# A change to a kernel

A Trainium2 kernel in raw Bass. Each change is traced through the code before it is run; then its result is given, and at the end why.

## The inputs

The reference program's inputs, by name, type and shape:

~~~text
L0_attn_a_x: float32 [4, 1024, 128]
L0_attn_a_v_w: float32 [128, 128]
L0_attn_a_v_b: float32 [128]
L0_attn_a_out_w: float32 [128, 128]
L0_attn_a_out_b: float32 [128]
L0_attn_a_qmod_w: float32 [128, 16]
L0_attn_a_qmod_b: float32 [16]
L0_attn_a_kmod_w: float32 [128, 16]
L0_attn_a_kmod_b: float32 [16]
L0_attn_a_gate_w: float32 [128, 256]
L0_attn_a_gate_b: float32 [256]
L0_attn_a_mod_w: float32 [128, 128]
L0_attn_a_mod_b: float32 [128]
L0_attn_a_mod_basis: float32 [8, 16, 16]
L0_attn_a_freqs: float32 [16, 16, 8, 2]
L0_attn_a_amps: float32 [16, 16, 8]
L0_attn_a_phases: float32 [16, 16, 8]
L0_attn_a_cq_w: float32 [128, 128]
L0_attn_a_ck_w: float32 [128, 128]
L0_attn_a_ffn_w1: float32 [128, 512]
L0_attn_a_ffn_b1: float32 [512]
L0_attn_a_ffn_w2: float32 [512, 128]
L0_attn_a_ffn_b2: float32 [128]
L0_attn_a_ln1_g: float32 [128]
L0_attn_a_ln1_b: float32 [128]
L0_attn_a_ln2_g: float32 [128]
L0_attn_a_ln2_b: float32 [128]
L0_attn_b_W_qkv: float32 [128, 3072]
L0_attn_b_W_f: float32 [64, 64]
L0_attn_b_b_f: float32 [64]
L0_attn_b_W_out: float32 [1024, 128]
L0_attn_b_b_out: float32 [128]
L0_ffn_gate_w: float32 [8, 128]
L0_ffn_lb_bias: float32 [8]
L0_ffn_w1: float32 [8, 128, 128]
L0_ffn_w2: float32 [8, 128, 128]
L0_ffn_cfc: float32 [128, 128]
L0_ffn_cproj: float32 [128, 128]
L1_attn_a_W_DQ: float32 [128, 32]
L1_attn_a_W_UQ: float32 [32, 128]
L1_attn_a_W_QR: float32 [32, 64]
L1_attn_a_W_DKV: float32 [128, 32]
L1_attn_a_W_UK: float32 [32, 128]
L1_attn_a_W_UV: float32 [32, 128]
L1_attn_a_W_KR: float32 [128, 4]
L1_attn_a_W_O: float32 [128, 128]
L1_attn_b_Wq: float32 [128, 1024]
L1_attn_b_Wkv: float32 [128, 128]
L1_attn_b_Wout: float32 [1024, 128]
L1_attn_b_bout: float32 [128]
L1_attn_b_rel_emb: float32 [32, 16]
L1_ffn_gate_w: float32 [8, 128]
L1_ffn_gate_b: float32 [8]
L1_ffn_rms_w: float32 [8]
L1_ffn_w1: float32 [8, 128, 256]
L1_ffn_b1: float32 [8, 256]
L1_ffn_w2: float32 [8, 256, 128]
L1_ffn_b2: float32 [8, 128]
~~~

## The kernel

This version passes the check below. Parts that the changes do not touch are left out, as marked.

~~~python
import math
from contextlib import ExitStack
import concourse.bass as bass
from concourse import mybir
F32 = mybir.dt.float32
BF16 = mybir.dt.bfloat16
I32 = mybir.dt.int32
ALU = mybir.AluOpType
ACT = mybir.ActivationFunctionType
AX = mybir.AxisListType
BATCH, SEQ, DIM = 4, 1024, 128
TOKENS = BATCH * SEQ
P = 128
GROUP_BLOCKS = 4
GROUP = GROUP_BLOCKS * P
# ... lines 16 to 20 left out
        self.eng, self.sem, self.per_turn, self.base, self.k = eng, sem, per_turn, turn * per_turn, 0
# ... lines 22 to 34 left out
    def sem(name):
        taken.append(nc.alloc_semaphore(f"{tag}_{name}"))
        return taken[-1]
# ... lines 38 to 46 left out
        ins = nc.vector.bn_aggr(S["mv"][:, k, :], S["st"][:, k, :])
# ... lines 48 to 58 left out
        ins = nc.vector.tensor_scalar(out[:, k, :], src(k), S["mv"][:, k, 0:1], S["y"][:, k:k + 1],
                                      ALU.subtract, ALU.mult)
# ... lines 61 to 63 left out
        ins = nc.vector.bn_stats(S["st"][:, k, :], src(k))
# ... lines 65 to 78 left out
    for dst, src in ((C["l0_w1"][:, 0:E, :], D["L0_ffn_w1T"].rearrange("e d h -> d e h")), (C["l0_w1"][:, E, :], D["L0_ffn_cfcT"]),
                     (C["l0_w2"][:, 0:E, :], D["L0_ffn_w2T"].rearrange("e h d -> h e d")), (C["l0_w2"][:, E, :], D["L0_ffn_cprojT"]),
                     (C["l0_gw"][:], D["L0_ffn_gate_wT"]), (C["l0_lb"][:], D["L0_ffn_lb_bias"].broadcast_to([P, E])),
                     (C["l0_rank"][:], D["rank"].broadcast_to([P, E]))):
# ... lines 83 to 85 left out
    for dst, src in ((C["l1_w1"][:], D["L1_ffn_w1"].rearrange("e d h -> d e h")),
                     (C["l1_w2"][:], D["L1_ffn_w2"].rearrange("t p d -> p t d")),
                     (C["l1_b1"][:], D["L1_ffn_b1"]), (C["l1_gw"][:], D["L1_ffn_gate_wT"]),
                     (C["l1_gb"][:], D["L1_ffn_gate_b"].broadcast_to([P, E])), (C["l1_rw"][:], D["L1_ffn_rms_w"].broadcast_to([P, E])),
                     (C["l1_b2"][:], D["L1_ffn_b2"].unsqueeze(0).broadcast_to([P, E, DIM]))):
        sp.dma_start(dst, src).then_inc(C["ffn1_in"], 16)
def l1_ffn(nc, D, x, C, tag, out=None):
# ... lines 93 to 97 left out
        def sb(name, shape, dt=F32):
            return ctx.enter_context(nc.sbuf_tensor(f"{tag}_{name}", shape, dt))
        def pb(name, shape, dt=F32):
            return ctx.enter_context(nc.psum_tensor(f"{tag}_{name}", shape, dt))
        sem = semaphores(nc, ctx, tag)
# ... lines 103 to 221 left out
                    ins = nc.tensor.transpose(pT[:, k * P:(k + 1) * P], xn[:, k, :], C["ident"][:])
# ... lines 223 to 259 left out
def l0_ffn(nc, D, x, C, tag, we_dram, ahead=None):
# ... lines 261 to 263 left out
    N = GROUPS * HT
    with ExitStack() as ctx:
        def sb(name, shape, dt=F32):
            return ctx.enter_context(nc.sbuf_tensor(f"{tag}_{name}", shape, dt))
        def pb(name, shape, dt=F32):
            return ctx.enter_context(nc.psum_tensor(f"{tag}_{name}", shape, dt))
        sem = semaphores(nc, ctx, tag)
# ... lines 271 to 352 left out
            def weigh(g, e):
                n = g * HT + e
                dve.wait_ge(s_ready, n + 1)
                if e == 0:
                    dve.wait_ge(we_in[g % 2], 16 * (g // 2 + 1))
                if n >= RING:
                    dve.wait_ge(hT_used, n - RING + 1)
                nc.vector.tensor_tensor(hT[:, n % RING, :], rT[:, n % RING, :], wB[:, g % 2, e, :], ALU.mult).then_inc(wb_used, 1)
# ... lines 361 to 449 left out
                    ins = nc.tensor.transpose(pT[:, k * P:(k + 1) * P], xn[:, gn % 2, k, :], C["ident"][:])
# ... lines 451 to 463 left out
                    ins = nc.tensor.transpose(pT[0:E, k * P:(k + 1) * P], we[:, k, :], C["ident"][:])
# ... lines 465 to 503 left out
def l0_attn_b(nc, D, x, C, W, tag):
    HEADS, HD = 16, 64
    INNER = HEADS * HD
    PAIRS = HEADS // 2
# ... lines 508 to 510 left out
    with ExitStack() as ctx:
        def sb(name, shape, dt=F32):
            return ctx.enter_context(nc.sbuf_tensor(f"{tag}_{name}", shape, dt))
        def pb(name, shape, dt=F32):
            return ctx.enter_context(nc.psum_tensor(f"{tag}_{name}", shape, dt))
        sem = semaphores(nc, ctx, tag)
# ... lines 517 to 519 left out
        ones, eps = sb("ones", [P, 1]), sb("eps", [P, 1])
# ... lines 521 to 580 left out
        def _(dve):
# ... lines 582 to 601 left out
            def take_key_sums(b):
                dve.wait_ge(ks_done, b + 1)
                for t4 in range(2):
                    for e in range(2):
                        lo = e * HD
# ... lines 607 to 661 left out
        def _(act):
# ... lines 663 to 665 left out
            def key_relu(b, tb, i):
                act.wait_ge(k_raw, b * 2 * TB + 2 * tb + i + 1)
                ks = kr[:, tb % RING, i * GROUP:(i + 1) * GROUP]
# ... lines 669 to 703 left out
        def _(pe):
# ... lines 705 to 712 left out
                    ins = nc.tensor.transpose(pT[:, k * P:(k + 1) * P], xn[:, gn % 2, k, :], C["ident"][:])
# ... lines 714 to 754 left out
            def weigh(b, half):
                pe.wait_ge(ksd_ready, b + 1)
                pe.wait_ge(m_ready, 2 * b + 2)
                pe.wait_ge(q_used, (b * HALVES + half + 1) * PAIRS)
                for t in range(PAIRS):
                    c = 32 * (t % 4)
                    ins = nc.tensor.matmul(pG[half][c:c + 32, :], ksd[:, t, :], qT[:, t, half * GROUP:(half + 1) * GROUP],
                                           start=(t < 4), stop=(t >= 4))
                ins.then_inc(nd_done, 1)
# ... lines 764 to 786 left out
            for h in range(HEADS):
                bank = (pG[0], pG[1], pY, pT)[h // 4]
# ... lines 789 to 831 left out
    for dst, src in ((W["wf"][:], D["L0_attn_b_W_f"]),
                     (W["wqkT"][:], D["L0_attn_b_WqkT"].rearrange("(h d) n -> d h n", d=64)),
                     (W["wvT"][:], D["L0_attn_b_WvT"].rearrange("(h d) n -> d h n", d=64)),
                     (W["wo"][:], D["L0_attn_b_W_out"].rearrange("(h d) n -> d h n", d=64)),
                     (W["bo"][:], D["L0_attn_b_b_out"].broadcast_to([P, DIM])),
                     (W["bf"][:], D["L0_attn_b_b_f2"]),
# ... lines 838 to 843 left out
        src = part[rows, par, p:p + 1, :].broadcast_to([rows.stop - rows.start, n, GROUP]) if repeat else part[rows, par, 0:n, :]
        sp.dma_start(dram[bass.ds(b, 1), pos:pos + n, :, cols].rearrange("o s p t -> p (o s) t"), src).then_inc(sent, 16)
def attention_rows(nc, C, tag, hd, q_stacks, k_stacks, products, table, v_at, out_dram=None, columns=None):
    HEADS = 64
    U = SEQ // P
    BLOCK = [(U // 2 + u) % U for u in range(U)]
    with ExitStack() as ctx:
        def sb(name, shape, dt=F32):
            return ctx.enter_context(nc.sbuf_tensor(f"{tag}_{name}", shape, dt))
        def pb(name, shape, dt=F32):
            return ctx.enter_context(nc.psum_tensor(f"{tag}_{name}", shape, dt))
        sem = semaphores(nc, ctx, tag)
        qs = [sb(f"qs{i}", [s["rows"], 2, SEQ], BF16) for i, s in enumerate(q_stacks)]
        ks = [s["resident"] if "resident" in s else sb(f"ks{i}", [s["rows"], 2, SEQ], BF16) for i, s in enumerate(k_stacks)]
# ... lines 858 to 866 left out
        pS = [pb(f"pS{i}", [P, SEQ]) for i in range(2)]
# ... lines 868 to 871 left out
        const_in, loaded, v_ready = sem("const_in"), [sem("loaded0"), sem("loaded1")], sem("v_ready")
        s_done, m_done, e_done, t_done = sem("s_done"), sem("m_done"), sem("e_done"), sem("t_done")
        x_act, x_dve, pv_done, rd_ready, norm_done, sent = (sem(n) for n in
# ... lines 875 to 884 left out
        per = {e: owner.count(e) for e in ("act", "dve")}
# ... lines 886 to 893 left out
        NL = sum(len(s["loads"](0)) for s in q_stacks + k_stacks if "loads" in s) + 1
# ... lines 895 to 948 left out
        def _(pe):
# ... lines 950 to 955 left out
            def scores(bh, par, u, slot, free=None):
# ... lines 957 to 961 left out
                lo = BLOCK[u] * P
# ... lines 963 to 978 left out
                        ins = nc.tensor.transpose(pX[c % 2][:, a - lo:a - lo + P], sg[:, u % 4, a:a + P], C["ident"][:])
# ... lines 980 to 995 left out
            def weigh(bh, par, u):
                if columns:
                    weigh_columns(bh, par, u)
                    return
                if u == 0:
                    pe.wait_ge(v_ready, bh + 1)
                    pe.wait_ge(norm_done, bh + 1)
                for c, (cu, lo, w) in enumerate(chunks):
                    if cu != u:
                        continue
                    copied(pe, bh, c)
                    for a in range(lo, lo + w, P):
                        ins = nc.tensor.matmul(pO[par][:, BLOCK[u] * hd:(BLOCK[u] + 1) * hd], pT[:, u % 2, a:a + P],
                                               vh[:, par, a // P, :], start=(u == 0 and a == 0),
                                               stop=(a + P == width[u]), skip_group_check=True)
                ins.then_inc(pv_done, 1)
# ... lines 1012 to 1015 left out
            with pe.Fori(0, HEADS // 2) as it:
                for s in range(2 * U):
# ... lines 1018 to 1022 left out
                    h0, u0 = place(s)
                    weigh(it * 2 + h0, h0, u0)
        def copies(eng, name, bh, u, out_sem, copy):
            for c, (cu, lo, w) in enumerate(chunks):
                if cu == u and owner[c] == name:
                    eng.wait_ge(t_done, bh * NC + c + 1)
                    copy(pT[:, u % 2, lo:lo + w], pX[c % 2][:, 0:w]).then_inc(out_sem, 1)
        @block.vector
        def _(dve):
            def add_min(par, u, n):
# ... lines 1033 to 1035 left out
                nc.vector.tensor_tensor_reduce(sg[:, u % 4, 0:w], pS[u % 2][:, 0:w], tab[:, par, SEQ - w:SEQ], 1.0, 3e38,
                                               ALU.add, ALU.min, mn[:, u % 4:u % 4 + 1]).then_inc(m_done, 1)
            def norm(bh, par):
                dve.wait_ge(pv_done, (bh + 1) * U)
# ... lines 1040 to 1043 left out
                nc.vector.tensor_tensor(co[:, :, par, :],
                                        pO[par][:, 0:U * hd].rearrange("p (u d) -> p u d", d=hd),
                                        bcast(rd[:], hd), ALU.mult).then_inc(norm_done, 1)
            if out_dram is not None:
                dve.sem_inc(sent, 16)
            dve.wait_ge(loaded[0], 16 * NL)
# ... lines 1050 to 1052 left out
            with dve.Fori(0, HEADS // 2) as it:
                for s in range(2 * U):
                    n = it * (2 * U) + s
                    h2, u2 = place(s + 2)
                    if u2 == 0:
                        dve.wait_ge(loaded[h2 % 2], (it * 2 + h2 + (2 - h2 % 2)) * (8 * NL))
# ... lines 1059 to 1064 left out
        def _(act):
            def exps(bh, par, u, n):
# ... lines 1067 to 1071 left out
                nc.scalar.activation(sg[:, u % 4, 0:w], sg[:, u % 4, 0:w], ACT.Exp, bias=mn[:, u % 4:u % 4 + 1],
                                     scale=-1.0, **sums).then_inc(e_done, 1)
            def copy(dst, src):
                return nc.scalar.activation(dst, src, ACT.Copy)
            def out_columns(bh, par, bank, turn):
                act.wait_ge(pv_done, bh * U + (4 if bank else 8))
                if bank:
                    act.wait_ge(col_sent[par], (turn + 1) * 32)
                nc.scalar.activation(co[:, par, bank * GROUP:(bank + 1) * GROUP], pO[bank][0:vw, :], ACT.Copy).then_inc(o_out, 1)
# ... lines 1081 to 1083 left out
            with act.Fori(0, HEADS // 2) as it:
# ... lines 1085 to 1089 left out
                        exps(it * 2 + h2, h2 % 2, u2, it * (2 * U) + s + 2)
                    h1, u1 = place(s + 1)
                    copies(act, "act", it * 2 + h1, u1, x_act, copy)
                    if not columns:
                        exps(it * 2 + h2, h2 % 2, u2, it * (2 * U) + s + 2)
                if columns:
# ... lines 1096 to 1104 stand in the diff
    DIAGONAL = {4: ((384, 128),), 5: ((256, 256),), 6: ((384, 128),), 7: ((128, 128), (384, 128)), 8: ((256, 256),)}
# ... lines 1106 to 1175 stand in the diff
            def send_rows(quad):
                sp.wait_ge(rows_ready, quad + 1)
                sp.dma_start(rows[quad % 2].rearrange("p (q t) -> q p t", t=P), mp[:, quad % 2]).then_inc(rows_out, 16)
# ... lines 1179 to 1185 stand in the diff
                for j in range(QUAD):
                    bh = quad * QUAD + j
                    for dst, lo, n in ((cx[bh * HD:(bh + 1) * HD, :], 0, HD), (den[bh:bh + 1, :], HD, 1)):
                        sp.dma_start(dst, co[j * 32 + lo:j * 32 + lo + n, par].rearrange("p a t -> p (a t)")).then_inc(sent[par], 16)
            load_stack(0)
# ... lines 1191 to 1195 left out
            for quad in range(QUADS):
                if quad:
                    if quad + 2 < QUADS:
                        load_stack(quad + 2)
                    if quad + 1 < QUADS:
                        load_table(quad + 1)
                    store(quad - 1)
                if quad + 1 < QUADS:
                    send_rows(quad + 1)
# ... lines 1205 to 1282 stand in the diff
                    if quad:
                        pe.wait_ge(o_out, quad * 2 - 1)
                if b == 6 and quad:
                    pe.wait_ge(o_out, quad * 2)
# ... lines 1287 to 1314 stand in the diff
            def copy_v(quad):
                if quad >= 2:
                    act.wait_ge(pv_done, (quad - 1) * NB)
                nc.scalar.activation(vh[:, quad % 2, :, :, 0:HD].rearrange("p j u d -> p u j d"),
                                     v_all[:, :, quad * (QUAD * HD):(quad + 1) * (QUAD * HD)].rearrange("p u (j d) -> p u j d", d=HD),
                                     ACT.Copy).then_inc(v_ready, 1)
            def parts(quad):
# ... lines 1322 to 1335 stand in the diff
                if half == 0 and quad >= 2:
                    act.wait_ge(sent[quad % 2], quad // 2 * (2 * QUAD * 16))
                nc.scalar.activation(co[:, quad % 2, half, :], pO[half][:], ACT.Copy).then_inc(o_out, 1)
            act.wait_ge(ones_set, 1)
            copy_v(0)
            copy_v(1)
            parts(0)
# ... lines 1343 to 1360 stand in the diff
                    if quad + 1 < QUADS:
                        copy_v(quad + 1)
            exp_added(QUADS * NB - 1)
            out(QUADS - 1, 0)
            out(QUADS - 1, 1)
# ... lines 1366 to 1427 stand in the diff
        cx = nc.dram_tensor(f"{tag}_ctx", (BATCH * DIM, SEQ), F32, kind="Internal").ap()
        den = nc.dram_tensor(f"{tag}_den", (BATCH * 16, SEQ), F32, kind="Internal").ap()
        with ExitStack() as inner:
            v_all = inner.enter_context(nc.sbuf_tensor(f"{tag}_v", [P, SEQ // P, BATCH * DIM], F32))
            pooled = inner.enter_context(nc.sbuf_tensor(f"{tag}_pooled", [P, BATCH], F32))
            NPOS = 6
            qd, kd = (nc.dram_tensor(f"{tag}_{n}", (BATCH + 1, NPOS, P, SEQ), BF16, kind="Internal").ap() for n in ("qd", "kd"))
            qm, km = (nc.dram_tensor(f"{tag}_{n}", (BATCH + 1, 3, 16, SEQ), BF16, kind="Internal").ap() for n in ("qm", "km"))
            table = nc.dram_tensor(f"{tag}_table", (2, 64, SEQ + P), F32, kind="Internal").ap()
            mods = [nc.dram_tensor(f"{tag}_mods{n}", (BATCH, n), F32, kind="Internal").ap() for n in (256, 128)]
            l0a_project(nc, D, x, C, f"{tag}p", h0, v_all, pooled, qd, kd, qm, km)
            l0a_table(nc, D, C, f"{tag}t", pooled, mods, table)
            rows = nc.dram_tensor(f"{tag}_rows", (2, 3, 4 * SEQ), BF16, kind="Internal").ap()
            attention_two_pass(nc, C, D, f"{tag}a", qd, kd, qm, km, table, rows, v_all, cx, den)
        l0a_output(nc, D, x, C, f"{tag}o", h0, cx, den, out)
def l0a_project(nc, D, x, C, tag, h0, v_all, pooled, qd, kd, qm, km):
    SCALE = -0.15 / 8 ** 0.5
    with ExitStack() as ctx:
        def sb(name, shape, dt=F32):
            return ctx.enter_context(nc.sbuf_tensor(f"{tag}_{name}", shape, dt))
        def pb(name, shape, dt=F32):
            return ctx.enter_context(nc.psum_tensor(f"{tag}_{name}", shape, dt))
        sem = semaphores(nc, ctx, tag)
# ... lines 1451 to 1458 left out
        f = {n: sb(f"f{n}", [rows, GROUP]) for n, rows in (("q", P), ("k", P), ("m", 32))}
        part = {n: sb(f"part{n}", [rows, 2, 3, GROUP], BF16) for n, rows in (("q", P), ("k", P), ("m", 32))}
        pT, pR, pQ, pK, pM, pV = (pb(n, [P, GROUP]) for n in ("pT", "pR", "pQ", "pK", "pM", "pV"))
        src = {"q": pQ, "k": pK, "m": f["m"]}
# ... lines 1463 to 1466 left out
        hi, rest, mid, low = ({n: sem(f"{n}_{w}") for n in "qkm"} for w in ("hi", "rest", "mid", "low"))
# ... lines 1468 to 1473 left out
        def _(sp):
            for dst, name in ((cq, "cq_w"), (ck, "ck_w"), (vw, "v_w"), (qmw, "qmw32"), (kmw, "kmw32"), (mb, "mb32")):
                sp.dma_start(dst[:], D[f"L0_attn_a_{name}"]).then_inc(w_in, 16)
            sp.dma_start(msign[:], D["msign"]).then_inc(w_in, 16)
            sp.dma_start(vb[:], D["L0_attn_a_v_b"].broadcast_to([P, DIM])).then_inc(w_in, 16)
            for d in (qd, kd):
                sp.dma_start(d[BATCH, :, 0:8, :], D["zeros"][0:48, :].rearrange("(s c) t -> s c t", c=8)).then_inc(zeroed, 16)
            for d in (qm, km):
# ... lines 1482 to 1580 left out
                    nc.tensor.transpose(pT[:, k * P:(k + 1) * P], xn[:, par, k, :], C["ident"][:])
# ... lines 1582 to 1606 left out
def l0a_table(nc, D, C, tag, pooled, mods, table):
# ... lines 1608 to 1611 left out
    with ExitStack() as ctx:
        def sb(name, shape, dt=F32):
            return ctx.enter_context(nc.sbuf_tensor(f"{tag}_{name}", shape, dt))
        def pb(name, shape, dt=F32):
            return ctx.enter_context(nc.psum_tensor(f"{tag}_{name}", shape, dt))
        sem = semaphores(nc, ctx, tag)
# ... lines 1618 to 1629 left out
        top, one, two = sb("top", [BH, 8]), sb("one", [BH, 1]), sb("two", [BH, 1])
# ... lines 1631 to 1635 left out
        pU = [pb(f"pU{i}", [P, SEQ]) for i in range(2)]
# ... lines 1637 to 1748 left out
            nc.tensor.transpose(pG[0:M, 0:BH], soft[:], C["ident"][0:BH, 0:BH]).then_inc(wt_done, 1)
# ... lines 1750 to 1760 left out
def divided_columns(sp, cx, den, dall, cg, dn, D_in, cg_in, c_in, rd_done, backwards=False):
# ... lines 1762 to 1766 left out
    for b in range(BATCH):
        for par in (0, 1):
            sp.wait_ge(c_in, b * 2 + par + 1)
            at = 1 - par if backwards else par
# ... lines 1771 to 1773 left out
def l0a_output(nc, D, x, C, tag, h0, cx, den, out=None):
    FT = 4
    with ExitStack() as ctx:
        def sb(name, shape, dt=F32):
            return ctx.enter_context(nc.sbuf_tensor(f"{tag}_{name}", shape, dt))
        def pb(name, shape, dt=F32):
            return ctx.enter_context(nc.psum_tensor(f"{tag}_{name}", shape, dt))
        sem = semaphores(nc, ctx, tag)
# ... lines 1782 to 1898 left out
                    ins = nc.tensor.transpose(pT[:, k * P:(k + 1) * P], h[:, par, k, :], C["ident"][:])
# ... lines 1900 to 1918 left out
                    ins = nc.tensor.transpose(pB[:, k * P:(k + 1) * P], fT[:, k * P:(k + 1) * P], C["ident"][:])
# ... lines 1920 to 1927 left out
def l1_attn_b(nc, D, x, C, tag, out=None):
    HD = 64
    with ExitStack() as ctx:
        ks = [ctx.enter_context(nc.sbuf_tensor(f"{tag}_k{i}", [P, (BATCH + 1) * SEQ], BF16)) for i in range(3)]
        qd = nc.dram_tensor(f"{tag}_qd", (BATCH + 1, 3, 16 * HD, SEQ), BF16, kind="Internal").ap()
# ... lines 1933 to 1951 left out
    HD, QT = 64, 8
    NB = 4
    SCALE = -0.125
    with ExitStack() as ctx:
        def sb(name, shape, dt=F32):
            return ctx.enter_context(nc.sbuf_tensor(f"{tag}_{name}", shape, dt))
        def pb(name, shape, dt=F32):
            return ctx.enter_context(nc.psum_tensor(f"{tag}_{name}", shape, dt))
        sem = semaphores(nc, ctx, tag)
# ... lines 1961 to 2090 left out
                    nc.tensor.transpose(pT[:, k * P:(k + 1) * P], xn[:, par, k, :], C["ident"][:])
# ... lines 2092 to 2113 left out
def l1b_output(nc, D, x, C, tag, cx, out=None):
    T = 8
    with ExitStack() as ctx:
        def sb(name, shape, dt=F32):
            return ctx.enter_context(nc.sbuf_tensor(f"{tag}_{name}", shape, dt))
        def pb(name, shape, dt=F32):
            return ctx.enter_context(nc.psum_tensor(f"{tag}_{name}", shape, dt))
        sem = semaphores(nc, ctx, tag)
# ... lines 2122 to 2189 left out
def l1_attn_a(nc, D, x, C, tag, out=None):
# ... lines 2191 to 2205 left out
        def sb(name, shape, dt=F32):
            return ctx.enter_context(nc.sbuf_tensor(f"{tag}_{name}", shape, dt))
        def pb(name, shape, dt=F32):
            return ctx.enter_context(nc.psum_tensor(f"{tag}_{name}", shape, dt))
        sem = semaphores(nc, ctx, tag)
# ... lines 2211 to 2221 left out
        pT, pL, pQ, pK, pR, pS, pV = (pb(n, [P, GROUP]) for n in ("pT", "pL", "pQ", "pK", "pR", "pS", "pV"))
        src = {"q": pQ, "k": pK, "r": f["r"]}
# ... lines 2224 to 2228 left out
        hi, rest, mid, low = ({n: sem(f"{n}_{w}") for n in "qkr"} for w in ("hi", "rest", "mid", "low"))
# ... lines 2230 to 2322 left out
                    ins = nc.tensor.transpose(pT[:, k * P:(k + 1) * P], xn[:, par, k, :], C["ident"][:])
# ... lines 2324 to 2349 left out
    HEADS, HD, ROWS, QUAD = 64, 8, 72, 4
    QUADS, U = HEADS // QUAD, SEQ // P
# ... lines 2352 to 2354 left out
    SLOTS, AHEAD = 12, 6
    UNITS = (((0, 1, 0, 512, 0), (1, 1, 0, 512, 512), (2, 1, 0, 512, 1024)),
             ((3, 1, 0, 512, 0), (4, 1, 0, 512, 512), (5, 1, 128, 384, 1024), (7, 1, 384, 128, 1408)),
             ((6, 1, 256, 256, 0), (0, 0, 0, 512, 512), (1, 0, 128, 384, 1024), (3, 0, 384, 128, 1408), (2, 0, 256, 256, 256)))
# ... lines 2359 to 2362 left out
        def sb(name, shape, dt=F32):
            return ctx.enter_context(nc.sbuf_tensor(f"{tag}_{name}", shape, dt))
        def pb(name, shape, dt=F32):
            return ctx.enter_context(nc.psum_tensor(f"{tag}_{name}", shape, dt))
# ... lines 2367 to 2442 left out
            def weigh(it, s):
                q, unit, piece = place(s)
                if piece == 0:
                    pe.wait_ge(e_done, it * TURN + s + QUAD)
                    if unit == 0:
                        pe.wait_ge(v_ready, it * 2 + q + 1)
                        pe.wait_ge(o_out, it * 4 + 2 * q + 1)
                if unit == 2 and piece == 1:
                    pe.wait_ge(o_out, it * 4 + 2 * q + 2)
                for n in PIECES[unit][piece]:
                    kb, half, first, w, at = UNITS[unit][n]
                    for j in range(QUAD):
                        ins = nc.tensor.matmul(pO[half][32 * j:32 * j + 32, first:first + w], vh[:, q, j, kb, :],
                                               e[:, (s - piece + j) % SLOTS, at:at + w], start=(kb == 0),
                                               stop=(kb == (2, 6)[half]), skip_group_check=True)
                ins.then_inc(pv_done, 1)
# ... lines 2459 to 2515 left out
        def sb(name, shape, dt=F32):
            return ctx.enter_context(nc.sbuf_tensor(f"{tag}_{name}", shape, dt))
        def pb(name, shape, dt=F32):
            return ctx.enter_context(nc.psum_tensor(f"{tag}_{name}", shape, dt))
# ... lines 2520 to 2714 left out
~~~

## The check

Each version is built for the chip and then run in the instruction-level simulator with its race detector on. The run must end, and the outputs must be finite and agree with the reference within bounds. A version can fail by a data race, a semaphore race, a deadlock, NaN or inf, wrong values, a read of memory that it has not written, or a refusal by the build. The simulator fills memory that was never written with NaN and refuses most reads of bytes that still belong to an earlier tile.

## Change 1, to the kernel above

~~~diff
--- before.py
+++ after.py
@@ -1096,9 +1096,14 @@
                     out_columns(it * 2 + 1, 1, 0, it)
 def attention_two_pass(nc, C, D, tag, qd, kd, qm, km, table, rows, v_all, cx, den):
     HEADS, HD, QUAD, U = 64, 8, 4, SEQ // P
-    QUADS = HEADS // QUAD
+    QUADS, PAIRS = HEADS // QUAD, QUAD // 2
+    HALF = P // 2
     ROWS, ALL = 54, 57
-    SLOTS, E_SLOTS = 3, 12
+    SLOTS, E_SLOTS, UNITS = 3, 8, 3
+    FIRST = (((0, 0, 512, 0),), ((0, 512, 512, 0),), ((1, 0, 512, 0),), ((1, 512, 384, 0), (7, 0, 128, 384)), ((2, 0, 512, 0),),
+             ((2, 512, 256, 0), (6, 0, 256, 256)), ((3, 0, 512, 0),), ((3, 512, 128, 0), (5, 0, 384, 128)), ((4, 0, 512, 0),))
+    FIRST_DIAGONAL = {1: ((384, 128),), 3: ((256, 256),), 5: ((128, 128), (384, 128)), 7: ((0, 128), (384, 128)), 8: ((384, 128),)}
+    MINIMA = ((0, 8), (8, 15), (16, 22), (24, 29), (32, 36), (29, 32), (22, 24), (15, 16))
     BANKS = (((0, 0, 512, 0),), ((1, 0, 512, 0),), ((2, 0, 512, 0),), ((3, 0, 512, 0),), ((4, 0, 512, 0),),
              ((5, 0, 384, 0), (7, 0, 128, 384)), ((0, 1, 512, 0),), ((6, 0, 256, 0), (2, 1, 256, 256)),
              ((1, 1, 384, 0), (3, 1, 128, 384)))
@@ -1106,70 +1111,78 @@
     TABLE_AT = (0, 128, 256, 384, 512, 640, 512, 768, 640)
     LAST_OF = (7, 8)
     NB = len(BANKS)
-    STEPS = NB * QUAD
+    STEPS = NB * PAIRS
     N = QUADS * STEPS
-    PAIR = [[(e, 0, 0)] if t == 0 else [(e, t, 0), (e, U - t, U - t)] for e in (0, 1) for t in range(4)] + [[(0, 4, 0), (1, 4, 4)]]
-    TILES = [[(2 * pair + e, u, at) for e, u, at in tile] for pair in (0, 1) for tile in PAIR]
-    NT = len(TILES)
-    AHEAD = 20
-    FILLS = [(0, t) for t in range(NT)]
-    for quad in range(1, QUADS):
-        FILLS += [(quad, 0), (quad, 1), (quad - 1, NT)] + [(quad, t) for t in range(2, NT)]
-    FILLS.append((QUADS - 1, NT))
-    TURN = {fill: w % 2 for w, fill in enumerate(FILLS)}
-    ADDED = 3
+    NT = len(FIRST) * PAIRS
+    AHEAD = 11
+    TURNED = STEPS - AHEAD + 2
+    FILLS = [("first", 0, t) for t in range(NT)] + [("first", 1, 0), ("first", 1, 1), ("first", 0, NT)]
+    FILLS += [("first", 1, t) for t in range(2, AHEAD)] + [("second", 0, 0)]
+    for n in range(N):
+        if n + 1 < N:
+            FILLS.append(("second", (n + 1) // STEPS, (n + 1) % STEPS))
+        if (n + AHEAD) // STEPS + 1 < QUADS:
+            FILLS.append(("first", (n + AHEAD) // STEPS + 1, (n + AHEAD) % STEPS))
+        if n % STEPS == TURNED and n // STEPS + 1 < QUADS:
+            FILLS.append(("first", n // STEPS + 1, NT))
+    PLACE = {fill: w for w, fill in enumerate(FILLS)}
     with ExitStack() as ctx:
         def sb(name, shape, dt=F32):
             return ctx.enter_context(nc.sbuf_tensor(f"{tag}_{name}", shape, dt))
         def pb(name, shape, dt=F32):
             return ctx.enter_context(nc.psum_tensor(f"{tag}_{name}", shape, dt))
         sem = semaphores(nc, ctx, tag)
-        qs, ks = sb("qs", [ALL, SLOTS, QUAD, SEQ], BF16), sb("ks", [ALL, SLOTS, QUAD, SEQ], BF16)
+        qs, ks = sb("qs", [P, SLOTS, PAIRS, SEQ], BF16), sb("ks", [P, SLOTS, PAIRS, SEQ], BF16)
         et = sb("et", [P, 2, QUAD, SEQ + P])
         vh = sb("vh", [P, 2, QUAD, U, 32])
-        e = sb("e", [P, E_SLOTS, GROUP])
+        e = sb("e", [P, E_SLOTS, 2, GROUP])
         co = sb("co", [P, 2, 2, GROUP])
         mask = sb("mask", [P, 2 * P], BF16)
-        low1 = sb("low1", [P, NT, U])
+        low1 = sb("low1", [P, PAIRS, 2, 4 * NB])
         low2 = sb("low2", [P, QUAD, U])
         rest = sb("rest", [QUAD * U, P])
         mp = sb("mp", [QUAD * U, 2, 3, P], BF16)
-        pP = [pb(f"pP{i}", [P, SEQ]) for i in range(2)]
-        pS = [pb(f"pS{i}", [P, GROUP]) for i in range(2)]
+        units = [pb(f"pU{i}", [P, 2 * GROUP]) for i in range(UNITS)]
         pO = [pb(f"pO{i}", [P, GROUP]) for i in range(2)]
         const_in, ones_set, v_ready = sem("const_in"), sem("ones_set"), sem("v_ready")
         stack_in, rows_in = [sem(f"stack_in{i}") for i in range(SLOTS)], [sem(f"rows_in{i}") for i in range(SLOTS)]
         et_in, sent = [sem("et_in0"), sem("et_in1")], [sem("sent0"), sem("sent1")]
-        p1_done, p1_low, low_step, low_ready, lowT_done = (sem(n) for n in ("p1_done", "p1_low", "low_step", "low_ready", "lowT_done"))
+        p1_done, p1_low, low_ready, lowT_done = (sem(n) for n in ("p1_done", "p1_low", "low_ready", "lowT_done"))
         hi_ready, rest_ready, mid_ready, rows_ready, rows_out = (sem(n) for n in
             ("hi_ready", "rest_ready", "mid_ready", "rows_ready", "rows_out"))
         s2_done, e_done, multiplied, added, f_done, pv_done, o_out = (sem(n) for n in
             ("s2_done", "e_done", "multiplied", "added", "f_done", "pv_done", "o_out"))
-        NL = 2 * QUAD + 2
+        NL = 2 * (QUAD + 2)
         block = ctx.enter_context(nc.Block())
+        def unit(fill):
+            return units[PLACE[fill] % UNITS]
         @block.sync
         def _(sp):
             sp.dma_start(mask[:], D["later_key"]).then_inc(const_in, 16)
-            for dst, src in ((qs[51:54], "minus_ones"), (ks[48:51], "ones"), (ks[54:57], "ones")):
-                sp.dma_start(dst.rearrange("p s j t -> p (s j) t"), D[src].unsqueeze(1).broadcast_to([3, SLOTS * QUAD, SEQ])).then_inc(const_in, 16)
+            for lo in (0, HALF):
+                for dst, at, src in ((qs, 51, "minus_ones"), (ks, 48, "ones"), (ks, 54, "ones")):
+                    sp.dma_start(dst[lo + at:lo + at + 3].rearrange("p s j t -> p (s j) t"),
+                                 D[src].unsqueeze(1).broadcast_to([3, SLOTS * PAIRS, SEQ])).then_inc(const_in, 16)
             def load_stack(quad):
                 slot, b = quad % SLOTS, quad // QUAD
                 if quad >= SLOTS:
                     sp.wait_ge(s2_done, (quad - SLOTS + 1) * STEPS)
                 h0 = quad % QUAD * QUAD
-                for dst, dots, singles, lo in ((qs, qd, qm, 48), (ks, kd, km, 51)):
+                for dst, dots, singles, at in ((qs, qd, qm, 48), (ks, kd, km, 51)):
                     for j in range(QUAD):
-                        h = h0 + j
-                        sp.dma_start(dst[0:48, slot, j, :], dots[b:b + 1, :, h * HD:(h + 1) * HD, :].rearrange("o s c t -> (o s) c t")
+                        h, lo = h0 + j, j % 2 * HALF
+                        sp.dma_start(dst[lo:lo + 48, slot, j // 2, :], dots[b:b + 1, :, h * HD:(h + 1) * HD, :].rearrange("o s c t -> (o s) c t")
                                      ).then_inc(stack_in[slot], 16)
-                    sp.dma_start(dst[lo:lo + 3, slot], singles[b, :, h0:h0 + QUAD, :]).then_inc(stack_in[slot], 16)
+                    for odd in (0, 1):
+                        lo = odd * HALF + at
+                        sp.dma_start(dst[lo:lo + 3, slot], singles[b, :, h0 + odd:h0 + QUAD:2, :]).then_inc(stack_in[slot], 16)
             def load_table(quad):
                 par = quad % 2
                 if quad >= 2:
-                    sp.wait_ge(multiplied, (quad - 1) * NB * ADDED)
+                    sp.wait_ge(multiplied, (quad - 1) * STEPS)
                     sp.wait_ge(added, (quad - 1) * NB)
                 for at, first, w in ((0, 0, SEQ), (SEQ, SEQ - P, P)):
-                    for kind, j, n in ((0, 0, ADDED), (1, ADDED, 1)):
+                    for kind, j, n in ((0, 0, 3), (1, 3, 1)):
                         sp.dma_start(et[:, par, j:j + n, at:at + w],
                                      bass.AP(table.tensor, (kind * HEADS + quad * QUAD + j) * (SEQ + P) + first,
                                              [[1, P], [SEQ + P, n], [1, w]])).then_inc(et_in[par], 16)
@@ -1179,7 +1192,10 @@
                 sp.wait_ge(rows_out, 16 * (quad + 1))
                 if quad >= SLOTS:
                     sp.wait_ge(s2_done, (quad - SLOTS + 1) * STEPS)
-                sp.dma_start(qs[ROWS:ALL, quad % SLOTS].rearrange("p j t -> p (j t)"), rows[quad % 2]).then_inc(rows_in[quad % SLOTS], 16)
+                by_head = rows[quad % 2].rearrange("p (r o t) -> p r o t", o=2, t=SEQ)
+                for odd in (0, 1):
+                    lo = odd * HALF + ROWS
+                    sp.dma_start(qs[lo:lo + 3, quad % SLOTS], by_head[:, :, odd, :]).then_inc(rows_in[quad % SLOTS], 16)
             def store(quad):
                 par = quad % 2
                 sp.wait_ge(o_out, quad * 2 + 2)
@@ -1205,78 +1221,82 @@
             store(QUADS - 1)
             for par in (0, 1):
                 sp.wait_ge(sent[par], QUADS // 2 * 2 * QUAD * 16)
-        def table_of(eng, n, src):
+        def table_of(eng, n, j, heads, src):
             quad, s = n // STEPS, n % STEPS
-            if s < QUAD:
+            if s < PAIRS:
                 eng.wait_ge(et_in[quad % 2], 64 * (quad // 2 + 1))
-            t, at = et[:, quad % 2, s % QUAD, :], TABLE_AT[s // QUAD]
-            if s // QUAD == 7:
-                return src.rearrange("p (a t) -> p a t", a=2), t[:, at:at + 256].unsqueeze(1).broadcast_to([P, 2, 256])
-            return src, t[:, at:at + GROUP]
+            t, at = et[:, quad % 2, j:j + heads, :], TABLE_AT[s // PAIRS]
+            if s // PAIRS == 7:
+                return src.rearrange("p h (a t) -> p h a t", a=2), t[:, :, at:at + 256].unsqueeze(2).broadcast_to([P, heads, 2, 256])
+            return src, t[:, :, at:at + GROUP]
         @block.gpsimd
         def _(pool):
             nc.gpsimd.memset(vh[:], 1.0).then_inc(ones_set, 1)
             for n in range(N):
-                g, j = n // QUAD, n % QUAD
-                if j != ADDED:
-                    pool.wait_ge(e_done, g * ADDED + j + 1)
-                    es, t = table_of(pool, n, e[:, n % E_SLOTS, :])
-                    nc.gpsimd.tensor_tensor(es, es, t, ALU.mult).then_inc(multiplied, 1)
+                pool.wait_ge(e_done, n + 1)
+                heads = 2 - n % PAIRS
+                es, t = table_of(pool, n, n % PAIRS * 2, heads, e[:, n % E_SLOTS, 0:heads, :])
+                nc.gpsimd.tensor_tensor(es, es, t, ALU.mult).then_inc(multiplied, 1)
         @block.tensor
         def _(pe):
+            def unit_free(fill):
+                w = PLACE[fill] - UNITS
+                if w >= 0:
+                    kind, quad, t = FILLS[w]
+                    if kind == "second":
+                        n = quad * STEPS + t
+                        pe.wait_ge(e_done, n + 1)
+                        if n % PAIRS == 1:
+                            pe.wait_ge(added, n // PAIRS + 1)
+                    elif t == NT:
+                        pe.wait_ge(rest_ready, quad + 1)
+                    else:
+                        pe.wait_ge(p1_low, quad * NT + t + 1)
+            def hide(banks, diagonal, heads=2):
+                ins = None
+                for at, w in diagonal:
+                    for odd in range(heads):
+                        ins = nc.tensor.matmul(banks[:, odd * GROUP + at:odd * GROUP + at + w], C["ident16"][:], mask[:, 0:w],
+                                               start=False, stop=True, skip_group_check=True)
+                return ins
             def first_pass(quad, t):
-                slot = quad % SLOTS
+                slot, pair, bank = quad % SLOTS, t // NB, t % NB
                 if t == 0:
                     pe.wait_ge(stack_in[slot], 16 * NL * (quad // SLOTS + 1))
-                tile_free(quad, t)
-                bank = pP[TURN[quad, t]]
-                started = set()
-                for j, u, at in TILES[t]:
-                    c, end = at * P, (at + U - u) * P
-                    k = 0
-                    while c < end:
-                        to = min(end, (c // GROUP + 1) * GROUP)
-                        nc.tensor.matmul(bank[:, c:to], qs[0:ROWS, slot, j, u * P:(u + 1) * P], ks[0:ROWS, slot, j, k:k + to - c],
-                                         start=(c // GROUP not in started), stop=True, skip_group_check=True)
-                        started.add(c // GROUP)
-                        k += to - c
-                        c = to
-                for j, u, at in TILES[t]:
-                    c = (at + U - u - 1) * P
-                    ins = nc.tensor.matmul(bank[:, c:c + P], C["ident16"][:], mask[:, 0:P], start=False, stop=True, skip_group_check=True)
+                unit_free(("first", quad, t))
+                banks = unit(("first", quad, t))
+                for i, (u, key, w, at) in enumerate(FIRST[bank]):
+                    for odd in (0, 1):
+                        lo = odd * HALF
+                        ins = nc.tensor.matmul(banks[:, odd * GROUP + at:odd * GROUP + at + w],
+                                               qs[lo:lo + ROWS, slot, pair, u * P:(u + 1) * P], ks[lo:lo + ROWS, slot, pair, key:key + w],
+                                               start=(i == 0), stop=True, skip_group_check=True)
+                ins = hide(banks, FIRST_DIAGONAL.get(bank, ())) or ins
                 ins.then_inc(p1_done, 1)
-            def tile_free(quad, t):
-                w = FILLS.index((quad, t))
-                if w >= 2:
-                    before, t_before = FILLS[w - 2]
-                    if t_before == NT:
-                        pe.wait_ge(rest_ready, before + 1)
-                    else:
-                        pe.wait_ge(p1_low, before * NT + t_before + 1)
             def turn_lows(quad):
-                tile_free(quad, NT)
+                unit_free(("first", quad, NT))
                 pe.wait_ge(low_ready, quad + 1)
-                nc.tensor.transpose(pP[TURN[quad, NT]][0:QUAD * U, 0:P], low2[:].rearrange("p j u -> p (j u)"), C["ident"][:]).then_inc(lowT_done, 1)
+                nc.tensor.transpose(unit(("first", quad, NT))[0:QUAD * U, 0:P], low2[:].rearrange("p j u -> p (j u)"),
+                                    C["ident"][:]).then_inc(lowT_done, 1)
             def second_pass(n):
                 quad, s = n // STEPS, n % STEPS
-                slot, j = quad % SLOTS, s % QUAD
+                slot, pair, bank = quad % SLOTS, s % PAIRS, s // PAIRS
                 if s == 0:
-                    pe.wait_ge(rows_in[slot], 16 * (quad // SLOTS + 1))
-                if n >= 2:
-                    g, before = (n - 2) // QUAD, (n - 2) % QUAD
-                    if before == ADDED:
-                        pe.wait_ge(added, g + 1)
-                    else:
-                        pe.wait_ge(e_done, g * ADDED + before + 1)
-                for i, (kb, half, w, at) in enumerate(BANKS[s // QUAD]):
-                    ins = nc.tensor.matmul(pS[n % 2][:, at:at + w], ks[:, slot, j, kb * P:(kb + 1) * P],
-                                           qs[:, slot, j, half * GROUP:half * GROUP + w], start=(i == 0), stop=True, skip_group_check=True)
-                for at, w in DIAGONAL.get(s // QUAD, ()) if j != ADDED else ():
-                    ins = nc.tensor.matmul(pS[n % 2][:, at:at + w], C["ident16"][:], mask[:, 0:w], start=False, stop=True, skip_group_check=True)
+                    pe.wait_ge(rows_in[slot], 32 * (quad // SLOTS + 1))
+                unit_free(("second", quad, s))
+                banks = unit(("second", quad, s))
+                for i, (kb, half, w, at) in enumerate(BANKS[bank]):
+                    for odd in (0, 1):
+                        lo = odd * HALF
+                        ins = nc.tensor.matmul(banks[:, odd * GROUP + at:odd * GROUP + at + w],
+                                               ks[lo:lo + ALL, slot, pair, kb * P:(kb + 1) * P],
+                                               qs[lo:lo + ALL, slot, pair, half * GROUP:half * GROUP + w],
+                                               start=(i == 0), stop=True, skip_group_check=True)
+                ins = hide(banks, DIAGONAL.get(bank, ()), 2 - pair) or ins
                 ins.then_inc(s2_done, 1)
             def weigh(g):
                 quad, b = g // NB, g % NB
-                pe.wait_ge(multiplied, (g + 1) * ADDED)
+                pe.wait_ge(multiplied, (g + 1) * PAIRS)
                 pe.wait_ge(f_done, g + 1)
                 if b == 0:
                     pe.wait_ge(v_ready, quad + 1)
@@ -1287,28 +1307,28 @@
                 for kb, half, w, at in BANKS[b]:
                     for j in range(QUAD):
                         ins = nc.tensor.matmul(pO[half][32 * j:32 * j + 32, 0:w], vh[:, quad % 2, j, kb, :],
-                                               e[:, (g * QUAD + j) % E_SLOTS, at:at + w], start=(kb == 0),
+                                               e[:, (g * PAIRS + j // 2) % E_SLOTS, j % 2, at:at + w], start=(kb == 0),
                                                stop=(kb == (6, 3)[half]), skip_group_check=True)
                 ins.then_inc(pv_done, 1)
-            pe.wait_ge(const_in, 64)
+            pe.wait_ge(const_in, 112)
             for t in range(NT):
                 first_pass(0, t)
-            for t in range(AHEAD // 2):
+            first_pass(1, 0)
+            first_pass(1, 1)
+            turn_lows(0)
+            for t in range(2, AHEAD):
                 first_pass(1, t)
-                if t == 1:
-                    turn_lows(0)
             second_pass(0)
             for n in range(N):
                 if n + 1 < N:
                     second_pass(n + 1)
-                if n % 2 == 0:
-                    quad, t = (n + AHEAD) // STEPS + 1, (n + AHEAD) % STEPS // 2
-                    if quad < QUADS:
-                        first_pass(quad, t)
-                if n % STEPS == STEPS - AHEAD + 3 and n // STEPS + 1 < QUADS:
+                if (n + AHEAD) // STEPS + 1 < QUADS:
+                    first_pass((n + AHEAD) // STEPS + 1, (n + AHEAD) % STEPS)
+                if n % STEPS == TURNED and n // STEPS + 1 < QUADS:
                     turn_lows(n // STEPS + 1)
-                if n % QUAD == 3 and n >= 2 * QUAD - 1:
-                    weigh(n // QUAD - 1)
+                if n % PAIRS == 1 and n // PAIRS >= 2:
+                    weigh(n // PAIRS - 2)
+            weigh(QUADS * NB - 2)
             weigh(QUADS * NB - 1)
         @block.scalar
         def _(act):
@@ -1322,14 +1342,14 @@
                 act.wait_ge(lowT_done, quad + 1)
                 if quad >= 2:
                     act.wait_ge(rows_out, 16 * (quad - 1))
-                bank = pP[TURN[quad, NT]]
-                nc.scalar.activation(mp[:, quad % 2, 0, :], bank[0:QUAD * U, 0:P], ACT.Copy, scale=-1.0).then_inc(hi_ready, 1)
+                nc.scalar.activation(mp[:, quad % 2, 0, :], unit(("first", quad, NT))[0:QUAD * U, 0:P], ACT.Copy,
+                                     scale=-1.0).then_inc(hi_ready, 1)
             def middle_parts(quad):
                 act.wait_ge(rest_ready, quad + 1)
                 nc.scalar.activation(mp[:, quad % 2, 1, :], rest[:], ACT.Copy).then_inc(mid_ready, 1)
             def exp_added(g):
                 act.wait_ge(added, g + 1)
-                es = e[:, (g * QUAD + ADDED) % E_SLOTS, :]
+                es = e[:, (g * PAIRS + 1) % E_SLOTS, 1, :]
                 nc.scalar.activation(es, es, ACT.Exp, scale=-1.0).then_inc(f_done, 1)
             def out(quad, half):
                 act.wait_ge(pv_done, quad * NB + LAST_OF[half] + 1)
@@ -1343,18 +1363,19 @@
             middle_parts(0)
             for n in range(N):
                 quad, s = n // STEPS, n % STEPS
-                if n % QUAD != ADDED:
-                    act.wait_ge(s2_done, n + 1)
-                    if n >= E_SLOTS:
-                        act.wait_ge(pv_done, (n - E_SLOTS) // QUAD + 1)
-                    nc.scalar.activation(e[:, n % E_SLOTS, :], pS[n % 2][:], ACT.Exp, scale=-1.0).then_inc(e_done, 1)
-                if n % QUAD == 1 and n >= QUAD:
-                    exp_added(n // QUAD - 1)
-                if s == STEPS - AHEAD + 4 and quad + 1 < QUADS:
+                act.wait_ge(s2_done, n + 1)
+                if n >= E_SLOTS:
+                    act.wait_ge(pv_done, (n - E_SLOTS) // PAIRS + 1)
+                heads = 2 - n % PAIRS
+                nc.scalar.activation(e[:, n % E_SLOTS, 0:heads, :].rearrange("p h t -> p (h t)"),
+                                     unit(("second", quad, s))[:, 0:heads * GROUP], ACT.Exp, scale=-1.0).then_inc(e_done, 1)
+                if n % PAIRS == 0 and n:
+                    exp_added(n // PAIRS - 1)
+                if s == TURNED + 1 and quad + 1 < QUADS:
                     parts(quad + 1)
-                if s == STEPS - AHEAD + 6 and quad + 1 < QUADS:
+                if s == TURNED + 2 and quad + 1 < QUADS:
                     middle_parts(quad + 1)
-                if quad and s == 1:
+                if quad and s == 3:
                     out(quad - 1, 0)
                 if quad and s == 5:
                     out(quad - 1, 1)
@@ -1366,62 +1387,56 @@
         @block.vector
         def _(dve):
             def add_table(n):
+                quad, s = n // STEPS, n % STEPS
                 dve.wait_ge(s2_done, n + 1)
                 if n >= E_SLOTS:
-                    dve.wait_ge(pv_done, (n - E_SLOTS) // QUAD + 1)
-                ss, t = table_of(dve, n, pS[n % 2][:])
-                es = table_of(dve, n, e[:, n % E_SLOTS, :])[0]
+                    dve.wait_ge(pv_done, (n - E_SLOTS) // PAIRS + 1)
+                ss, t = table_of(dve, n, 3, 1, unit(("second", quad, s))[:, GROUP:].unsqueeze(1))
+                es = table_of(dve, n, 3, 1, e[:, n % E_SLOTS, 1:2, :])[0]
                 nc.vector.tensor_tensor(es, ss, t, ALU.add).then_inc(added, 1)
             def first_lows(quad, t):
                 dve.wait_ge(p1_done, quad * NT + t + 1)
                 if quad and t == 0:
                     dve.wait_ge(low_ready, quad)
-                nc.vector.tensor_reduce(low1[:, t, :], pP[TURN[quad, t]][:].rearrange("p (u t) -> p u t", t=P),
+                nc.vector.tensor_reduce(low1[:, t // NB, :, t % NB * 4:t % NB * 4 + 4],
+                                        unit(("first", quad, t))[:].rearrange("p (h u t) -> p h u t", h=2, t=P),
                                         AX.X, ALU.min).then_inc(p1_low, 1)
             def second_lows(quad):
                 dve.wait_ge(p1_low, (quad + 1) * NT)
                 if quad:
                     dve.wait_ge(lowT_done, quad)
-                pairs = low1[:].rearrange("p (q t) u -> p q t u", q=2)
-                for u in range(U):
-                    n = U - u
-                    if u == 4:
-                        src = pairs[:, :, 8, :].rearrange("p q (e u) -> p q e u", e=2)
-                    else:
-                        t, lo = (u, 0) if u < 4 else (U - u, u)
-                        src = pairs[:, :, t:t + 5:4, lo:lo + n]
-                    ins = nc.vector.tensor_reduce(low2[:, :, u].rearrange("p (q e) -> p q e", e=2), src, AX.X, ALU.min)
+                by_head = low1[:].rearrange("p r h u -> p (r h) u")
+                for u, (lo, hi) in enumerate(MINIMA):
+                    ins = nc.vector.tensor_reduce(low2[:, :, u], by_head[:, :, lo:hi], AX.X, ALU.min)
                 ins.then_inc(low_ready, 1)
             def remainder(quad):
                 dve.wait_ge(hi_ready, quad + 1)
-                bank = pP[TURN[quad, NT]]
-                nc.vector.scalar_tensor_tensor(rest[:], bank[0:QUAD * U, 0:P], -1.0, mp[:, quad % 2, 0, :], ALU.mult,
-                                               ALU.subtract).then_inc(rest_ready, 1)
+                nc.vector.scalar_tensor_tensor(rest[:], unit(("first", quad, NT))[0:QUAD * U, 0:P], -1.0, mp[:, quad % 2, 0, :],
+                                               ALU.mult, ALU.subtract).then_inc(rest_ready, 1)
             def remainder_low(quad):
                 dve.wait_ge(mid_ready, quad + 1)
                 nc.vector.tensor_tensor(mp[:, quad % 2, 2, :], rest[:], mp[:, quad % 2, 1, :], ALU.subtract).then_inc(rows_ready, 1)
             for t in range(NT):
                 first_lows(0, t)
             second_lows(0)
-            for t in range(AHEAD // 2):
+            first_lows(1, 0)
+            first_lows(1, 1)
+            remainder(0)
+            remainder_low(0)
+            for t in range(2, AHEAD):
                 first_lows(1, t)
-                if t == 1:
-                    remainder(0)
-                    remainder_low(0)
             for n in range(N):
-                after, more = n % STEPS - (STEPS - AHEAD), n // STEPS + 1 < QUADS
-                if after == 0 and more:
+                s, more = n % STEPS, n // STEPS + 1 < QUADS
+                if s == STEPS - AHEAD and more:
                     second_lows(n // STEPS + 1)
-                if n % 2 == 0:
-                    quad, t = (n + AHEAD) // STEPS + 1, (n + AHEAD) % STEPS // 2
-                    if quad < QUADS:
-                        first_lows(quad, t)
-                if after == 5 and more:
+                if s == TURNED + 2 and more:
                     remainder(n // STEPS + 1)
-                if after == 8 and more:
+                if s == TURNED + 3 and more:
                     remainder_low(n // STEPS + 1)
-                if n % QUAD == ADDED:
+                if n % PAIRS == 1:
                     add_table(n)
+                if (n + AHEAD) // STEPS + 1 < QUADS:
+                    first_lows((n + AHEAD) // STEPS + 1, (n + AHEAD) % STEPS)
 def l0_attn_a(nc, D, x, C, tag, out=None):
     with ExitStack() as ctx:
         h0 = ctx.enter_context(nc.sbuf_tensor(f"{tag}_h0", [P, BLOCKS, DIM], F32))
~~~

### Trace

1. Hunks in order.
- Constants: `PAIRS`=2, `HALF`=64 and `UNITS`=3 are added and `E_SLOTS` goes from 12 to 8; `FIRST`, `FIRST_DIAGONAL` and `MINIMA` replace `PAIR`/`TILES`; `STEPS`=18, `N`=288, `NT`=18, `AHEAD`=11, `TURNED`=9. `FILLS`/`PLACE` now cover both passes.
- Buffers: `qs`/`ks` become [128,3,2,1024], `e` becomes [128,8,2,512], `low1` becomes [128,2,2,36]. `pP`/`pS` become three two-bank `units`. `low_step` goes.
- Sync: constants, stacks and rows go to partitions 0 and 64; `NL`=12; `load_table` waits change.
- `rows_in` gets two DMAs.
- `table_of` and Pool: several heads per call, every n.
- PE: `unit_free`, `hide`, both passes, `weigh`, loop order.
- ACT: one exp per n, new positions for `parts`, `middle_parts` and `out`.
- DVE: `add_table`, lows, remainder, new order.

2. Space. Per partition `qs`+`ks` fall from 48 KiB to 24 KiB and `e` grows from 24 to 32 KiB; `low1` stays at 576 bytes. SBUF shrinks. PSUM: 3*2 banks + 2 `pO` = 8 banks, exactly the partition's eight, as before (4+2+2). It fits.

3. DMA counts. `const_in`: mask plus 2*3 DMAs = 7*16 = 112, and PE waits `const_in, 112`. Stack: per `dst` 4 + 2 = 6, times two = 12 = `NL`. Rows: two DMAs, and PE waits `32 * (quad // SLOTS + 1)`. Each wait is for the full count.

4. Do the stacks hold the right heads? Head j goes to half j%2, pair j//2. Singles `h0 + odd:h0 + QUAD:2` at h0=12, odd=1 gives heads 13 and 15, shape [3,2,1024], matching `dst[lo:lo+3, slot]`. Rows `(r o t)` splits head 2r+o. `qs` rows: 0-47 dots, 48-50 singles, 51-53 minus ones, 54-56 minima; `ks`: 48-50 ones, 51-53 singles, 54-56 ones. The upper half covers 64..120. Every row read by `lo:lo + ALL` has a writer; rows 57-63 and 121-127 are never read.

5. Are two row tiles ever in one bank? The PSUM rule in the Trainium skill says different row tiles must not write one bank at once. `banks[:, odd * GROUP + at...]` gives odd=0 the first bank and odd=1 the second. `hide` uses K=128, whose rows overlap both tiles, and `weigh` uses K=128 into `pO`. No concurrent pair of row tiles shares a bank. Operands start at partitions 0 and 64, legal tile rows. The `i == 0` start clears only its own bank; later column ranges find clear bits and overwrite.

6. `FIRST` coverage. Query block u needs 8-u key blocks. u0: 512+512. u1: 512+384, u7: 128. u2: 512+256, u6: 256. u3: 512+128, u5: 384. u4: 512. Sum 36 blocks = 9 banks. Diagonals are each last block: bank 1 at 384; bank 3 at 256 and 384, written as (256,256); bank 5 at 128 and 384; bank 7 at 0 and 384; bank 8 at 384. All agree; the two-block mask was already used that way by `DIAGONAL` 5.

7. `MINIMA`, four columns per bank: u0 0-8, u1 8-15, u7 15, u2 16-22, u6 22-24, u3 24-29, u5 29-32, u4 32-36. The tuple in u order is the same. `low1` destination [128,2,4] matches the reduced [128,2,4,128]. `by_head` has index 2r+h = j, as `low2` needs.

8. Second pass heads. Formerly the mask was skipped for j=3. Now `hide(..., 2 - pair)` masks both heads of pair 0 and only j=2 of pair 1. Pool takes tables 0:2, then 2:3; DVE takes 3. For bank 7 the views are [128,h,2,256] on both sides, three free dims. `et_in` is waited at s=0,1 by Pool and s=1 by DVE. `hide(...) or ins` falls back to the last product when there is no diagonal; otherwise the last mask product is last in PE order, and matmuls complete in order.

9. PSUM reuse, with `w = PLACE[fill] - UNITS`. In the steady state fills run S(n), F(n-1), S(n+1), F(n). F(n) follows S(n): it waits `e_done` n+1 and, for odd n, `added` n//2+1. For odd n ACT reads bank one and DVE bank two, and both are waited. S(n+1) follows F(n-2): `p1_low`. T is released by `rest_ready`, which itself follows `hi_ready`, so ACT's read is covered. The PE issue order matches `FILLS` in the prologue too: 18, two, T, nine, S0.

10. Could it deadlock at start? T(0) needs F(0,17) and `low_ready` 1, which DVE gives before `first_lows(1, 0)`. F(1,4) needs T(0): `remainder(0)` stands after `first_lows(1, 1)` and needs ACT `parts(0)`, already queued. S0 needs rows, hence `remainder_low(0)`, placed before lows 2..10. First F(1,11) needs F(1,10); then S2 needs S0, F(1,12) needs S1: `add_table(1)` precedes `first_lows(1, 12)`. It runs.

11. Around the turn in quad q. DVE s=7: `second_lows(q+1)` after low 17 at s=6, before `first_lows(q+2, 0)`, which waits `low_ready` q+2. PE s=9: S10, F, T (T follows the F of step 8). ACT s=10: exp, then `parts`. PE s=10: S11 follows S10, whose exp precedes `parts`. PE s=11: S12 follows T; DVE s=11 does `remainder` first, needing only ACT s=10. ACT s=11 `middle_parts` needs that remainder; DVE s=12 finishes. No cycle. In quad 14 F stops at s=7: T follows S8, S11 follows S9, S13 follows T; all earlier steps.

12. `e` ring. exp(n) waits `pv_done` (n-8)//2+1. For n=8 that is weigh(0), issued at PE n=5. weigh(g) needs `f_done` g+1 from ACT step 2g+2 and `multiplied` 2g+2; PE issues it at 2g+5. Slots 2g%8 and (2g+1)%8 match the exp and DVE writes. Last: the loop ends with weigh(141), then 142 and 143; `exp_added(143)` follows ACT's loop.

13. `pO`. weigh of the previous quad's b=7 is at s=1 and b=8 at s=3; `out` at s=3 and s=5 comes no earlier. weigh(b=0) at s=5 waits `o_out` 2q-1 from ACT s=3; b=6 at s=17 waits 2q. ordered, without a cycle.

14. Sync. First F of quad q+2 is at s=7; `load_stack(q+2)` waits `s2_done` q*18, already reached. `load_table` waits `multiplied` (quad-1)*18, one increment per n, and `added` (quad-1)*9. DRAM `rows` reuse: rows of q+2 become ready during quad q+1's second pass, after PE waited `rows_in` for q. The preamble of `load_stack` calls is partly left out, but F(1,0) still precedes `turn_lows(0)` as it did.

15. Weighing. No fault was found. The riskiest new access is the shared rotation of three units, where F(n) overwrites S(n); `pe.wait_ge(e_done, n + 1)` with `pe.wait_ge(added, n // PAIRS + 1)` closes it. Residual doubt lies in the builder's handling of the views with three free dims and in how the simulator orders row tiles. The forecast is a pass.

Verdict before the run: it passes the check (chance of passing: 86 in 100).

### Result

The version passed the check. It also gave the right result on a Trainium2 chip.

## Why change 1 passed

A near version failed with a data race:

~~~text
PsumBankConflict: PSUM bank conflict (core 0): PE WRITE(l0aa_pU1) and the earlier PE WRITE(l0aa_pU1) both use PSUM bank 2, partitions 0-31, and nothing orders them: the earlier instruction is PE instruction #208 and engine PE is only synchronized with PE instructions through #203. PSUM collision: two Tensor Engine matmuls from different row tiles (stationary operands at SBUF partitions 0 and 64, tiling mode 64x128) write the same PSUM bank quadrant (partitions 0-127 and 0-127) without ordering. The PE array runs different row tiles of one tiling mode concurrently; on trn2 this is NRT error 1004 (PSUM_COLLISION) at 4 or more fp32 columns per matmul and silently wrong sums at 1-2 columns.
[cut]
~~~

From that version to this one:

~~~diff
--- before.py
+++ after.py
@@ -1253,10 +1253,10 @@
                     else:
                         pe.wait_ge(p1_low, quad * NT + t + 1)
-            def hide(banks, diagonal):
+            def hide(banks, diagonal, heads=2):
                 ins = None
                 for at, w in diagonal:
-                    for odd, lo in ((0, 0), (1, HALF), (0, HALF), (1, 0)):
-                        ins = nc.tensor.matmul(banks[:, odd * GROUP + at:odd * GROUP + at + w], C["ident16"][lo:lo + HALF, :],
-                                               mask[lo:lo + HALF, 0:w], start=False, stop=True, skip_group_check=True)
+                    for odd in range(heads):
+                        ins = nc.tensor.matmul(banks[:, odd * GROUP + at:odd * GROUP + at + w], C["ident16"][:], mask[:, 0:w],
+                                               start=False, stop=True, skip_group_check=True)
                 return ins
             def first_pass(quad, t):
@@ -1293,5 +1293,5 @@
                                                qs[lo:lo + ALL, slot, pair, half * GROUP:half * GROUP + w],
                                                start=(i == 0), stop=True, skip_group_check=True)
-                ins = hide(banks, DIAGONAL.get(bank, ())) or ins
+                ins = hide(banks, DIAGONAL.get(bank, ()), 2 - pair) or ins
                 ins.then_inc(s2_done, 1)
             def weigh(g):
~~~

Moving heads to partitions 0 and 64 makes the products two different row tiles. PSUM holds them apart through `banks[:, odd * GROUP + at...]`: `odd` picks both the stationary partitions (`lo = odd * HALF`) and the bank, so a bank gets products from one row tile only. The mask, which goes to both banks, could most easily have broken this. It uses the whole `C["ident16"][:]`, a full 128-row operand and so not one of two 64-row tiles.

The near version split the mask by `for odd, lo in ((0, 0), (1, HALF), (0, HALF), (1, 0))`. The bank of `odd` 0 then got a write from partition 0 and one from partition 64 with no wait between. The message names `l0aa_pU1`, bank 2, stationary operands at 0 and 64, "tiling mode 64x128". Bank 2 is the `odd` 0 bank of that unit. The first diagonal, `FIRST_DIAGONAL` 1, falls in unit 1, so it is the likely place.

The rule is in the message and in the Trainium skill's PSUM page: different row tiles of one tiling mode may not write one bank and quadrant unordered. The skill's TensorE page says matmuls start and complete in order, yet tiles overlap in time, so program order alone does not protect the bank. This version also gave the right result on a chip; the near version on a chip is not run.

The trace in hindsight. Step 5 decided it: `odd=0 the first bank and odd=1 the second`, with the K=128 mask overlapping both tiles. That is what the near version broke. Step 15 ranked the three-unit rotation as the riskiest access instead. Its waits do hold: F(n) stands three places after S(n). Recounts agree: 7 DMAs give 112, `NL` is 12, 36 key blocks fill 9 banks, weigh(0) comes at n=5, and the loop ends with weigh(141). The result settles the two doubts of step 15, the views with three free dims and the simulator's treatment of row tiles. Step 14 leaned partly on left-out `load_stack` calls.

To carry over. When a change places operands at partitions 0 and 64 to use two row tiles, list every matmul into each PSUM bank, masks included, and check that no bank gets unordered writes from both row tiles of one tiling mode.
